# A change to a kernel

A Trainium2 kernel in raw Bass. Each change is traced through the code before it is run; then its result is given, and at the end why.

## The reference

~~~python
import numpy as np
import jax
import jax.numpy as jnp
def _softmax(x, axis=-1):
    return jax.nn.softmax(x, axis=axis)
def _gelu(x):
    return jax.nn.gelu(x, approximate=True)
def _silu(x):
    return jax.nn.silu(x)
def _sigmoid(x):
    return jax.nn.sigmoid(x)
def _layernorm(x, axis=-1, eps=1e-05):
    m = jnp.mean(x, axis=axis, keepdims=True)
    v = jnp.var(x, axis=axis, keepdims=True)
    return (x - m) / jnp.sqrt(v + eps)
def _scatter_add(tgt, idx, src, axis=0):
    return tgt.at[idx].add(src)
def _segment_sum(src, seg, n):
    return jax.ops.segment_sum(src, seg, n)
kernel_name = 'mk_adj_preln_d1_adj_r2_ccd68d'
def setup_inputs(seed: int=0):
    np.random.seed(seed)
    _w = jnp.asarray
    def _rec_inputs():
        import jax
        import jax.numpy as jnp
        _gk = jax.random.key(seed)
        x = -9.806e-05 + 1 * jax.random.normal(jax.random.fold_in(_gk, 1), (4096, 64), jnp.float32)
        _a = jax.random.bernoulli(jax.random.fold_in(_gk, 2), 0.00390625, (4096, 4096))
        _a = jnp.logical_or(_a, jnp.swapaxes(_a, -1, -2))
        _a = jnp.logical_or(_a, jnp.eye(4096, dtype=bool))
        _af = _a.astype(jnp.float32)
        adj = _af
        return (x, adj)
    x, adj = _rec_inputs()
    def _L0_gnn_setup():
        import jax, jax.numpy as jnp
        import numpy as np
        N, D_IN, D_OUT = (4096, 64, 64)
        MAX_NEIGH = 100
        DECAY = 0.5
        key = jax.random.key(seed)
        k1, k2, k3, k4 = jax.random.split(key, 4)
        stdv = 1.0 / np.sqrt(D_OUT)
        inputs = {'input': jax.random.normal(k1, (N, D_IN), dtype=jnp.float32), 'adj': jax.random.randint(k2, (N, N), 0, 2).astype(jnp.float32), 'weight': jax.random.uniform(k3, (D_IN, D_OUT), minval=-stdv, maxval=stdv, dtype=jnp.float32), 'bias': jax.random.uniform(k4, (D_OUT,), minval=-stdv, maxval=stdv, dtype=jnp.float32)}
        return inputs
    _L0_gnn_all = _L0_gnn_setup()
    _L0_gnn_in = {k: v for k, v in _L0_gnn_all.items() if k in ('weight', 'bias')}
    del _L0_gnn_all
    return {'x': x, 'adj': adj, 'L0_gnn_weight': _L0_gnn_in['weight'], 'L0_gnn_bias': _L0_gnn_in['bias']}
def reference(x, adj, L0_gnn_weight, L0_gnn_bias):
    import jax
    import jax.numpy as jnp
    def _L0_gnn_ref(input, adj, weight, bias):
        import jax, jax.numpy as jnp
        import numpy as np
        N, D_IN, D_OUT = (4096, 64, 64)
        MAX_NEIGH = 100
        DECAY = 0.5
        support = input @ weight
        mask = (adj != 0).astype(support.dtype)
        rank = jnp.cumsum(mask, axis=1)
        deg = rank[:, -1:]
        k = jnp.minimum(deg, float(MAX_NEIGH))
        pos = rank - (deg - k)
        w = mask * jnp.where(pos > 0, DECAY ** (k - pos), 0.0)
        out = w @ support + bias
        return out
    h = jnp.maximum(_layernorm(x, axis=-1), 0.0)
    x = x + _L0_gnn_ref(h, adj, L0_gnn_weight, L0_gnn_bias)
    return x
_drawn_inputs = setup_inputs
def setup_inputs(seed=0):
    import zlib
    import numpy as np
    out = dict(_drawn_inputs(seed))
    spreads = {}
    factors = {}
    for name, (base, spread) in spreads.items():
        noise = np.random.default_rng([zlib.crc32(name.encode()), seed]).standard_normal(out[name].shape)
        drawn = base * np.exp(spread * noise) if base else spread * noise
        out[name] = jnp.asarray(drawn.astype(out[name].dtype))
    for name, factor in factors.items():
        out[name] = (out[name] * factor).astype(out[name].dtype)
    return out
~~~

## The kernel

This version passes the check below.

~~~python
from contextlib import ExitStack
import concourse.bass as bass
from concourse import mybir
F32 = mybir.dt.float32
BF16 = mybir.dt.bfloat16
I16 = mybir.dt.int16
ALU = mybir.AluOpType
ACT = mybir.ActivationFunctionType
AX_X = mybir.AxisListType.X
P = 128
RT = 2
W = 124
CARRY = P - W
G3 = 3
PANEL_GROUPS = [3, 3, 3, 2]
PANELS = len(PANEL_GROUPS)
MAX_NEIGH = 100
EPS = 1e-5
EXP_BITS = 128
SHIFT = 127 - MAX_NEIGH
OFF = 8192.0
BITS0 = EXP_BITS * (MAX_NEIGH - OFF)
def gnn_layer(nc, x, adj, weight, bias, out):
    N, D = x.shape
    NT = N // P
    BI = RT * P
    NB = N // BI
    NC = (N - P) // W + 1
    NG = NC // G3
    NQ = NC - 1
    assert NQ * W + P == N and NG * G3 == NC and sum(PANEL_GROUPS) == NG and NQ % CARRY == 0 and NB % 2 == 0
    GW = G3 * W
    PW = max(PANEL_GROUPS) * GW + CARRY
    SP3 = 3 * D
    LAG = 4
    LC = NG + LAG
    LG = LC + 2
    KP = NQ // 2
    HALF = KP * W
    ST = KP + 1
    LN = [(0, KP // 2), (KP // 2, ST)]
    RUN = KP // 2
    XB = 4
    TOTALS = {3: (1, 9), 7: (9, 21)}
    group0 = [sum(PANEL_GROUPS[:q]) for q in range(PANELS)]
    panel_of = [q for q in range(PANELS) for _ in range(PANEL_GROUPS[q])]
    adj_v = adj.rearrange("(b t p) c -> b p t c", t=RT, p=P)
    out_v = out.rearrange("(b t p) d -> b p t d", t=RT, p=P)
    x_v = x.rearrange("(t p) d -> p t d", p=P)
    with ExitStack() as ctx:
        def sb(name, shape, dt):
            return ctx.enter_context(nc.sbuf_tensor(name, shape, dt))
        def psum(name, shape, dt):
            return ctx.enter_context(nc.psum_tensor(name, shape, dt))
        def sem(name):
            return ctx.enter_context(nc.semaphore(name))
        panel = sb("panel", [P, 2 * PANELS, RT, PW], F32)
        panel_hi = panel[:].rearrange("p q t c -> p (q t c)").bitcast(BF16).rearrange(
            "p (q t c h) -> p q t c h", q=2 * PANELS, t=RT, h=2)[:, :, :, :, 1]
        mask = sb("mask", [P, 2, NC, BI], BF16)
        right = sb("right", [P, 2, BI], BF16)
        wts = sb("wts", [P, NG, G3, BI], I16)
        wts_bf = wts[:].rearrange("p g k i -> p (g k i)").bitcast(BF16).rearrange(
            "p (g k i) -> p g k i", g=NG, k=G3)
        supp = sb("supp", [P, NC, 3, D], BF16)
        ident = sb("ident", [P, P], BF16)
        ident_f = sb("ident_f", [P, P], F32)
        tri = sb("tri", [P, P], BF16)
        tri_last = sb("tri_last", [P, P], BF16)
        ones = sb("ones", [P, P], BF16)
        left = sb("left", [P, 2 * NQ], BF16)
        wsb = sb("wsb", [P, 2, D], F32)
        bias_sb = sb("bias_sb", [P, D], F32)
        xs = sb("xs", [P, NT, D], F32)
        xb = sb("xb", [P, NT, D], F32)
        xr = sb("xr", [P, 2, ST, D], F32)
        xc = sb("xc", [P, 2, ST, D], F32)
        sq = sb("sq", [P, 2, ST, D], F32)
        hn = sb("hn", [P, ST, 2, D], F32)
        hT = sb("hT", [P, ST, P], F32)
        s_r = sb("s_r", [P, 2, RUN, 2, D], F32)
        stat = sb("stat", [P, 7, 2, ST], F32)
        root_of_0 = sb("root_of_0", [D, 1], F32)
        agg = sb("agg", [P, RT, SP3], F32)
        part = sb("part", [P, 2, RT, D], F32)
        res = sb("res", [P, RT, D], F32)
        ps_t = psum("ps_t", [P, 2, 1024], BF16)
        ps_c = psum("ps_c", [P, 2, 1024], F32)
        ps_o = psum("ps_o", [P, 512], F32)
        ps_r = psum("ps_r", [P, 512], F32)
        panel_in = [sem(f"panel_in{q}") for q in range(2 * PANELS)]
        xr_in = [sem(f"xr_in{g}") for g in range(2)]
        w_zero = sem("w_zero")
        x_in = [sem(f"x_in{g}") for g in range(XB)]
        w_in = sem("w_in")
        bias_in = sem("bias_in")
        consts = sem("consts")
        ln_step = sem("ln_step")
        ln_centred = sem("ln_centred")
        ln_mean = sem("ln_mean")
        ln_square = sem("ln_square")
        ln_var = sem("ln_var")
        ln_sqrt = sem("ln_sqrt")
        h_ready = sem("h_ready")
        h_turned = sem("h_turned")
        hT_ready = sem("hT_ready")
        s_product = sem("s_product")
        s_high = sem("s_high")
        s_rest = sem("s_rest")
        s_middle = sem("s_middle")
        s_ready = sem("s_ready")
        xb_ready = sem("xb_ready")
        turned = sem("turned")
        masked = sem("masked")
        totalled = sem("totalled")
        right_ready = sem("right_ready")
        right_in = sem("right_in")
        counted = sem("counted")
        weighed = sem("weighed")
        gathered = sem("gathered")
        agg_ready = sem("agg_ready")
        add_step = sem("add_step")
        res_ready = sem("res_ready")
        stored = sem("stored")
        CONSTS = 8
        FEATURES_AT = (5, 6)
        SUPPORT_AT = (8, 9, 10)
        REST_AT = (9, 11, 12)
        products = [(0, RUN), (RUN, RUN), (KP, 1)]
        def product(g):
            n = products[g][1]
            bank = ps_o[:, P:2 * P] if g == 2 else ps_c[:, g, :]
            return bank.rearrange("p (k a d) -> p k a d", a=2, d=D)[:, 0:n]
        def supp_part(g, i):
            k0, n = products[g]
            if g == 2:
                return supp[:, KP:NC:KP, i, :].rearrange("p (k a) d -> p k a d", k=1)
            return supp[:, 0:NQ, i, :].rearrange("p (a k) d -> p k a d", a=2)[:, k0:k0 + n]
        block = ctx.enter_context(nc.Block())
        @block.sync
        def _(sp):
            def load(b, q):
                slot, c0, n = b % 2 * PANELS + q, group0[q] * GW, PANEL_GROUPS[q] * GW + CARRY
                if b >= 2:
                    sp.wait_ge(turned, (b - 2) * NG + group0[q] + PANEL_GROUPS[q])
                if b == 2 and q == 0:
                    sp.wait_ge(right_in, 16)
                before = b * PANELS + q - 2
                if before >= 0:
                    sp.wait_ge(panel_in[before % (2 * PANELS)], (before // (2 * PANELS) + 1) * 16)
                sp.dma_start(panel[:, slot, :, 0:n], adj_v[b, :, :, c0:c0 + n]).then_inc(panel_in[slot], 16)
            def store(b):
                sp.wait_ge(res_ready, b + 1)
                sp.dma_start(out_v[b], res[:]).then_inc(stored, 16)
            for g in range(2):
                for a in range(2):
                    r0 = a * HALF + g * RUN * P
                    sp.dma_start(xr[:, a, g * RUN:(g + 1) * RUN, :],
                                 x[r0:r0 + RUN * P, :].rearrange("(p t) d -> p t d", p=P)).then_inc(xr_in[g], 16)
                    if g == 1:
                        r0 = (a + 1) * HALF
                        sp.dma_start(xr[:, a, KP, :], x[r0:r0 + P, :]).then_inc(xr_in[g], 16)
            for b in range(NB):
                if b % XB == 2:
                    t0, n = b // XB * NT // XB, NT // XB
                    sp.dma_start(xs[:, t0:t0 + n, :], x_v[:, t0:t0 + n, :]).then_inc(x_in[b // XB], 16)
                for q in range(PANELS):
                    load(b, q)
                    if q == 1 and b >= 4:
                        store(b - 4)
            for b in range(NB - 4, NB):
                store(b)
            sp.wait_ge(stored, 16 * NB)
        @block.gpsimd
        def _(pool):
            done = [0]
            def const(ins):
                done[0] += 1
                ins.then_inc(consts, 1)
                pool.wait_ge(consts, done[0])
            def select(dst, src, op, fill, base, step, channel):
                const(nc.gpsimd.affine_select(out=dst, in_=src, compare_op=op, fill=fill, base=base,
                                              pattern=[[step, dst.shape[1]]], channel_multiplier=channel))
            const(nc.gpsimd.memset(ones[:], 1.0))
            select(ident[:], ones[:], ALU.is_equal, 0.0, 0, -1, 1)
            select(tri_last[:], ones[:], ALU.is_gt, 0.0, 0, -1, 1)
            select(tri_last[:], tri_last[:], ALU.not_equal, -OFF, 0, -1, 1)
            select(tri[:], tri_last[:], ALU.is_gt, 0.0, W, -1, 0)
            select(left[:, 0:NQ], ones[:, 0:NQ], ALU.is_gt, 0.0, W, 0, -1)
            const(nc.gpsimd.memset(left[:, NQ:2 * NQ], 0.0))
            select(ident_f[:], ones[:], ALU.is_equal, 0.0, 0, -1, 1)
            t0, t1 = LN[1]
            pool.wait_ge(ln_mean, 1)
            nc.gpsimd.tensor_tensor(
                xc[:, :, t0:t1, :], xr[:, :, t0:t1, :],
                stat[:, 1, :, t0:t1].rearrange("p a (t e) -> p a t e", e=1).to_broadcast([P, 2, t1 - t0, D]),
                ALU.subtract).then_inc(ln_centred, 1)
            pool.dma_start(bias_sb[:], bias.partition_broadcast(P)).then_inc(bias_in, 16)
            pool.wait_ge(bias_in, 16)
            def finish(b, first):
                pool.wait_ge(agg_ready, b + 1)
                nc.gpsimd.tensor_tensor(part[:, 0], agg[:, :, 2 * D:3 * D], agg[:, :, D:2 * D],
                                        ALU.add).then_inc(add_step, 1)
                pool.wait_ge(add_step, b * 2 + 1)
                nc.gpsimd.tensor_tensor(part[:, 1], part[:, 0], agg[:, :, 0:D], ALU.add).then_inc(add_step, 1)
                pool.wait_ge(add_step, b * 2 + 2)
                if not first:
                    pool.wait_ge(stored, b * 16)
                nc.gpsimd.tensor_tensor(res[:], part[:, 1], xb[:, bass.ds(b * RT, RT), :],
                                        ALU.add).then_inc(res_ready, 1)
            for g in range(3):
                pool.wait_ge(s_middle, g + 1)
                nc.gpsimd.tensor_tensor(supp_part(g, 2), s_r[:, g % 2, 0:products[g][1]], supp_part(g, 1),
                                        ALU.subtract).then_inc(s_ready, 1)
            for g in range(XB):
                t0, n = g * NT // XB, NT // XB
                pool.wait_ge(x_in[g], 16)
                nc.gpsimd.tensor_tensor(
                    xb[:, t0:t0 + n, :], xs[:, t0:t0 + n, :],
                    bias_sb[:].rearrange("p (a d) -> p a d", a=1).to_broadcast([P, n, D]), ALU.add).then_inc(xb_ready, 1)
                pool.wait_ge(xb_ready, g + 1)
                if g == 0:
                    finish(0, True)
                with pool.Fori(g * NB // XB + (g == 0), (g + 1) * NB // XB) as b:
                    finish(b, False)
        @block.scalar
        def _(act):
            act.wait_ge(w_zero, 1)
            act.dma_start(wsb[0:D, 0, :], weight).then_inc(w_in, 16)
            act.dma_start(wsb[D:P, 1, :], weight).then_inc(w_in, 16)
            nc.scalar.activation(root_of_0[:], wsb[:, 1, 0:1][0:D], ACT.Sqrt)
            def square(g):
                t0, t1 = LN[g]
                act.wait_ge(ln_centred, g + 1)
                nc.scalar.activation(sq[:, :, t0:t1, :], xc[:, :, t0:t1, :], ACT.Square).then_inc(ln_square, 1)
            def root(g):
                t0, t1 = LN[g]
                act.wait_ge(ln_var, g + 1)
                nc.scalar.activation(stat[:, 3, :, t0:t1], stat[:, 2, :, t0:t1], ACT.Sqrt).then_inc(ln_sqrt, 1)
            def copy_h(g):
                act.wait_ge(h_turned, g + 1)
                t0 = g * RUN
                nc.scalar.copy(hT[:, t0:t0 + RUN, :].rearrange("d t p -> d (t p)").rearrange("d (p t) -> d t p", t=RUN),
                               ps_c[:, g, :].rearrange("d (t p) -> d t p", t=RUN)).then_inc(hT_ready, 1)
                if g == 1:
                    nc.scalar.copy(hT[:, KP, :], ps_o[:, 0:P]).then_inc(hT_ready, 1)
            def high(g):
                act.wait_ge(s_product, g + 1)
                nc.scalar.mul(supp_part(g, 0), product(g), 2.0 ** SHIFT).then_inc(s_high, 1)
            def middle(g):
                n = products[g][1]
                act.wait_ge(s_rest, 2 * (g + 1))
                nc.scalar.copy(supp_part(g, 1), s_r[:, g % 2, 0:n]).then_inc(s_middle, 1)
            def spread(k, par):
                act.wait_ge(right_ready, k + 1)
                act.dma_start(mask[W:P, par, 0:NQ, :], right[:, par, :]).then_inc(right_in, 16)
            square(0)
            square(1)
            root(0)
            root(1)
            copy_h(0)
            copy_h(1)
            high(0)
            high(1)
            middle(0)
            high(2)
            spread(0, 0)
            middle(1)
            middle(2)
            def weigh(k, v, first):
                act.wait_ge(counted, k * NG + v + 1)
                if not first:
                    act.wait_ge(gathered, (k - 1) * NG + v + 1)
                nc.scalar.activation(wts[:, v].rearrange("p k i -> p (k i)"), ps_c[:, (k_par[0] * NG + v) % 2, 0:G3 * BI],
                                     ACT.Relu, bias=BITS0, scale=-float(EXP_BITS)).then_inc(weighed, 1)
            k_par = [0]
            def steps(k, par, n):
                for v in range(NG):
                    if v == 1 and n >= 2:
                        spread(k - 1, 1 - par)
                    j = v - LC % NG
                    back = 1 + (j < 0)
                    if n >= back:
                        k_par[0] = (par + back) % 2
                        weigh(k - back, j % NG, n == back)
            steps(0, 0, 0)
            steps(1, 1, 1)
            steps(2, 0, 2)
            steps(3, 1, 3)
            with act.Fori(2, NB // 2) as m:
                steps(m * 2, 0, 3)
                steps(m * 2 + 1, 1, 3)
            spread(NB - 1, 1)
            for j in range(NG - LC % NG, NG):
                k_par[0] = 0
                weigh(NB - 2, j, False)
            for j in range(NG):
                k_par[0] = 1
                weigh(NB - 1, j, False)
        @block.vector
        def _(dve):
            done = [0]
            def link(ins):
                done[0] += 1
                ins.then_inc(ln_step, 1)
                dve.wait_ge(ln_step, done[0])
            def stage1(k, par, v, n):
                dve.wait_ge(turned, k * NG + v + 1)
                if n >= 2:
                    dve.wait_ge(counted, (k - 2) * NG + v + 1)
                nc.vector.tensor_scalar(mask[:, par, G3 * v:G3 * v + G3, :].rearrange("p k i -> p (k i)"),
                                        ps_t[:, (par * NG + v) % 2, 0:G3 * BI], 0.0, None,
                                        ALU.not_equal).then_inc(masked, 1)
            def take_right(k, par, n):
                dve.wait_ge(totalled, k + 1)
                if n >= 2:
                    dve.wait_ge(right_in, (k - 1) * 16)
                nc.vector.tensor_copy(right[:, par, :], ps_r[:, 0:BI]).then_inc(right_ready, 1)
            def collect(k, n):
                dve.wait_ge(gathered, (k + 1) * NG)
                if n >= 1:
                    dve.wait_ge(add_step, k * 2)
                nc.vector.tensor_copy(agg[:].rearrange("p t d -> p (t d)"), ps_o[:, 0:RT * SP3]).then_inc(agg_ready, 1)
            def rest_after(step):
                for g in range(3):
                    if REST_AT[g] == step:
                        rest(g)
            def steps(k, par, n):
                for v in range(NG):
                    if v == LG % NG and n >= 2:
                        collect(k - 2, n - 2)
                    stage1(k, par, v, n)
                    if v == 0 and n >= 1:
                        take_right(k - 1, 1 - par, n - 1)
                    if n == 1:
                        rest_after(NG + v)
            def rows(a, g):
                return a[:, :, LN[g][0]:LN[g][1], :]
            def col(i, g):
                return stat[:, i, :, LN[g][0]:LN[g][1]]
            def wide(i, g):
                t0, t1 = LN[g]
                return col(i, g).rearrange("p a (t e) -> p a t e", e=1).to_broadcast([P, 2, t1 - t0, D])
            def centre(g):
                dve.wait_ge(xr_in[g], 32 * (g + 1))
                link(nc.vector.tensor_reduce(col(0, g), rows(xr, g), AX_X, ALU.add))
                mean = nc.vector.tensor_scalar(col(1, g), col(0, g), 1.0 / D, None, ALU.mult)
                if g == 1:
                    mean.then_inc(ln_mean, 1)
                else:
                    link(mean)
                    nc.vector.tensor_tensor(rows(xc, g), rows(xr, g), wide(1, g), ALU.subtract).then_inc(ln_centred, 1)
            def variance(g):
                dve.wait_ge(ln_square, g + 1)
                link(nc.vector.tensor_reduce(col(5, g), rows(sq, g), AX_X, ALU.add))
                nc.vector.tensor_scalar(col(2, g), col(5, g), 1.0 / D, EPS, ALU.mult, ALU.add).then_inc(ln_var, 1)
            def normalise(g):
                dve.wait_ge(ln_sqrt, g + 1)
                link(nc.vector.reciprocal(col(4, g), col(3, g)))
                link(nc.vector.tensor_tensor(col(0, g), col(4, g), col(4, g), ALU.mult))
                link(nc.vector.tensor_tensor(col(5, g), col(0, g), col(2, g), ALU.mult))
                link(nc.vector.tensor_scalar(col(0, g), col(5, g), -0.5, 1.5, ALU.mult, ALU.add))
                link(nc.vector.tensor_tensor(col(6, g), col(0, g), col(4, g), ALU.mult))
                for a in range(2):
                    nc.vector.scalar_tensor_tensor(
                        out=hn[:, LN[g][0]:LN[g][1], a, :], in0=rows(xc, g)[:, a], scalar=0.0, in1=wide(6, g)[:, a],
                        op0=ALU.max, op1=ALU.mult).then_inc(h_ready, 1)
            def rest(g):
                n = products[g][1]
                dve.wait_ge(s_high, g + 1)
                if g == 2:
                    dve.wait_ge(s_ready, 1)
                for a in range(2):
                    nc.vector.scalar_tensor_tensor(out=s_r[:, g % 2, 0:n, a], in0=product(g)[:, :, a],
                                                   scalar=2.0 ** SHIFT, in1=supp_part(g, 0)[:, :, a], op0=ALU.mult,
                                                   op1=ALU.subtract).then_inc(s_rest, 1)
            nc.vector.memset(wsb[:], 0.0).then_inc(w_zero, 1)
            centre(0)
            centre(1)
            variance(0)
            stage1(0, 0, 0, 0)
            normalise(0)
            variance(1)
            stage1(0, 0, 1, 0)
            normalise(1)
            for v in range(2, NG):
                stage1(0, 0, v, 0)
                rest_after(v)
            steps(1, 1, 1)
            steps(2, 0, 2)
            steps(3, 1, 3)
            with dve.Fori(2, NB // 2) as m:
                steps(m * 2, 0, 4)
                steps(m * 2 + 1, 1, 4)
            take_right(NB - 1, 1, 3)
            collect(NB - 2, 3)
            collect(NB - 1, 3)
        @block.tensor
        def _(pe):
            def turn(k, par, v, n):
                q = panel_of[v]
                slot = par * PANELS + q
                if v == group0[q]:
                    pe.wait_ge(panel_in[slot], (k // 2 + 1) * 16 if isinstance(k, int) else (k_half[0] + 1) * 16)
                if n >= 1 or v >= 2:
                    pe.wait_ge(masked, k * NG + v - 1)
                for i in range(G3):
                    c = (v - group0[q]) * G3 + i
                    for t in range(RT):
                        ins = nc.tensor.transpose(ps_t[:, (par * NG + v) % 2, (i * RT + t) * P:(i * RT + t + 1) * P],
                                                  panel_hi[:, slot, t, c * W:c * W + P], ident[:])
                ins.then_inc(turned, 1)
            def totals(k, par, c0, c1, n):
                pe.wait_ge(masked, k * NG + (c1 - 1) // G3 + 1)
                if c0 == 1 and n >= 1:
                    pe.wait_ge(right_ready, k)
                for c in range(c0, c1):
                    r = c % CARRY * NQ
                    ones_left = ones[:, 0:NQ] if c == NQ else left[:, NQ - c:2 * NQ - c]
                    ins = nc.tensor.matmul(ps_r[r:r + NQ, 0:BI], ones_left, mask[:, par, c, :],
                                           start=(c <= CARRY), stop=(c > NQ - CARRY))
                if c1 == NC:
                    ins.then_inc(totalled, 1)
            def count(k, par, v):
                if v == 0:
                    pe.wait_ge(right_in, (k + 1) * 16)
                if not (isinstance(k, int) and k == 0 and v < 2):
                    pe.wait_ge(weighed, k * NG + v - 1)
                if isinstance(k, int) and k == 0 and v == 0:
                    pe.wait_ge(s_rest, 6)
                c, out_c = G3 * v, ps_c[:, (par * NG + v) % 2, :]
                flat = mask[:, par, c:c + G3, :].rearrange("p k i -> p (k i)")
                nc.tensor.matmul(out_c[:, 0:2 * BI], tri[:], flat[:, 0:2 * BI], start=True, stop=True)
                nc.tensor.matmul(out_c[:, 2 * BI:3 * BI], tri_last[:] if v == NG - 1 else tri[:],
                                 flat[:, 2 * BI:3 * BI], start=True, stop=True).then_inc(counted, 1)
            def gather(k, par, v, n):
                pe.wait_ge(weighed, k * NG + v + 1)
                if v == 0 and n >= 1:
                    pe.wait_ge(agg_ready, k)
                if n == 0 and k == 0:
                    pe.wait_ge(s_ready, 1 if G3 * (v + 1) <= RUN else 3)
                for i in range(G3):
                    c = G3 * v + i
                    for t in range(RT):
                        ins = nc.tensor.matmul(ps_o[:, t * SP3:(t + 1) * SP3], wts_bf[:, v, i, t * P:(t + 1) * P],
                                               supp[:, c, :, :].rearrange("p k d -> p (k d)"),
                                               start=(c == 0 and t == 0), stop=(c == NC - 1),
                                               skip_group_check=True)
                ins.then_inc(gathered, 1)
            k_half = [0]
            def stage2(k, par, n, v):
                for lag, what in ((LC, "count"), (LG, "gather")):
                    j = v - lag % NG
                    back = lag // NG + (j < 0)
                    if n < back:
                        continue
                    if what == "count":
                        count(k - back, (par + back) % 2, j % NG)
                    else:
                        gather(k - back, (par + back) % 2, j % NG, n - back)
            def features(g):
                pe.wait_ge(h_ready, 2 * (g + 1))
                for t in range(RUN):
                    ins = nc.tensor.transpose(ps_c[:, g, t * P:(t + 1) * P],
                                              hn[:, g * RUN + t, :, :].rearrange("p a d -> p (a d)"), ident_f[:])
                if g == 1:
                    ins = nc.tensor.transpose(ps_o[:, 0:P], hn[:, KP, :, :].rearrange("p a d -> p (a d)"), ident_f[:])
                ins.then_inc(h_turned, 1)
            def support(g):
                k0, n = products[g]
                pe.wait_ge(hT_ready, min(2 * g + 1, 3))
                if g == 0:
                    pe.wait_ge(w_in, 32)
                flat = hT[:].rearrange("d t p -> d (t p)")
                for i in range(n):
                    r = KP * P if g == 2 else (k0 + i) * W
                    ins = nc.tensor.matmul(product(g)[:, i].rearrange("p a d -> p (a d)"), flat[:, r:r + P],
                                           wsb[:].rearrange("p a d -> p (a d)"), start=True, stop=True)
                ins.then_inc(s_product, 1)
            def steps(k, par, n):
                for v in range(NG):
                    turn(k, par, v, n)
                    if n <= 1:
                        prologue(n * NG + v)
                    if v == 0 and n >= 1:
                        totals(k - 1, 1 - par, 21, NC, n - 1)
                    if v in TOTALS:
                        totals(k, par, *TOTALS[v], n)
                    stage2(k, par, n, v)
            def prologue(step):
                for g in range(2):
                    if FEATURES_AT[g] == step:
                        features(g)
                for g in range(3):
                    if SUPPORT_AT[g] == step:
                        support(g)
            pe.wait_ge(consts, CONSTS)
            steps(0, 0, 0)
            steps(1, 1, 1)
            steps(2, 0, 2)
            steps(3, 1, 3)
            with pe.Fori(2, NB // 2) as m:
                k_half[0] = m
                steps(m * 2, 0, 4)
                steps(m * 2 + 1, 1, 4)
            totals(NB - 1, 1, 21, NC, 3)
            for v in range(LG):
                if v < LC:
                    j = v - LC % NG
                    count(NB - 1 - (j < 0), 1 - (j < 0), j % NG)
                j = v - LG % NG
                gather(NB - 1 - (j < 0), 1 - (j < 0), j % NG, 3)
_INS = ["x", "adj", "L0_gnn_weight", "L0_gnn_bias"]
def kernel(**inputs):
    import numpy as _np
    import concourse.bacc as _bacc
    from concourse import mybir as _mybir
    from concourse.bass_utils import run_bass_kernel_spmd as _run
    nc = _bacc.Bacc("TRN2", target_bir_lowering=False, num_devices=1)
    arrays, args = {}, []
    for name in _INS:
        a = _np.ascontiguousarray(inputs[name])
        arrays[f"in_{name}_dram"] = a
        args.append(nc.dram_tensor(f"in_{name}_dram", a.shape, _mybir.dt.from_np(a.dtype), kind="ExternalInput").ap())
    shape = arrays["in_x_dram"].shape
    args.append(nc.dram_tensor("out_0_dram", shape, _mybir.dt.float32, kind="ExternalOutput").ap())
    gnn_layer(nc, *args)
    r = _run(nc, [arrays], core_ids=[0])
    return r.results[0]["out_0_dram"]
~~~

## The check

Each version is built for the chip and then run in the instruction-level simulator with its race detector on. The run must end, and the outputs must be finite and agree with the reference within bounds. A version can fail by a data race, a semaphore race, a deadlock, NaN or inf, wrong values, a read of memory that it has not written, or a refusal by the build. The simulator fills memory that was never written with NaN and refuses most reads of bytes that still belong to an earlier tile.

## Change 1, to the kernel above

~~~diff
--- before.py
+++ after.py
@@ -38,8 +38,8 @@
     KP = NQ // 2
     HALF = KP * W
     ST = KP + 1
-    LN = [(0, KP // 2), (KP // 2, ST)]
     RUN = KP // 2
+    HW = RUN * P
     XB = 4
     TOTALS = {3: (1, 9), 7: (9, 21)}
     group0 = [sum(PANEL_GROUPS[:q]) for q in range(PANELS)]
@@ -73,13 +73,14 @@
         bias_sb = sb("bias_sb", [P, D], F32)
         xs = sb("xs", [P, NT, D], F32)
         xb = sb("xb", [P, NT, D], F32)
-        xr = sb("xr", [P, 2, ST, D], F32)
-        xc = sb("xc", [P, 2, ST, D], F32)
-        sq = sb("sq", [P, 2, ST, D], F32)
-        hn = sb("hn", [P, ST, 2, D], F32)
-        hT = sb("hT", [P, ST, P], F32)
-        s_r = sb("s_r", [P, 2, RUN, 2, D], F32)
-        stat = sb("stat", [P, 7, 2, ST], F32)
+        xr = sb("xr", [P, ST, 2, D], F32)
+        xT = sb("xT", [P, ST * P], F32)
+        hT = sb("hT", [P, ST * P], F32)
+        sqT = sb("sqT", [P, ST * P], F32)
+        s_r = sb("s_r", [P, 3, RUN, 2, D], F32)
+        stat = sb("stat", [P, 6, 2 * ST], F32)
+        centre = sb("centre", [P, P], F32)
+        average = sb("average", [P, 2], F32)
         root_of_0 = sb("root_of_0", [D, 1], F32)
         agg = sb("agg", [P, RT, SP3], F32)
         part = sb("part", [P, 2, RT, D], F32)
@@ -96,15 +97,15 @@
         bias_in = sem("bias_in")
         consts = sem("consts")
         ln_step = sem("ln_step")
-        ln_centred = sem("ln_centred")
-        ln_mean = sem("ln_mean")
-        ln_square = sem("ln_square")
+        x_turned = sem("x_turned")
+        xT_ready = sem("xT_ready")
+        x_centred = sem("x_centred")
+        h_ready = sem("h_ready")
+        squared = sem("squared")
         ln_var = sem("ln_var")
         ln_sqrt = sem("ln_sqrt")
-        h_ready = sem("h_ready")
-        h_turned = sem("h_turned")
-        hT_ready = sem("hT_ready")
         s_product = sem("s_product")
+        s_scaled = sem("s_scaled")
         s_high = sem("s_high")
         s_rest = sem("s_rest")
         s_middle = sem("s_middle")
@@ -122,19 +123,29 @@
         add_step = sem("add_step")
         res_ready = sem("res_ready")
         stored = sem("stored")
-        CONSTS = 8
-        FEATURES_AT = (5, 6)
-        SUPPORT_AT = (8, 9, 10)
-        REST_AT = (9, 11, 12)
+        CONSTS_X = 9
+        CONSTS = 15
+        SUPPORT_AT = (0, 1, 1)
+        SCALE_AT = 3
+        REST_AT = (5, 6, 7)
         products = [(0, RUN), (RUN, RUN), (KP, 1)]
         def product(g):
             n = products[g][1]
-            bank = ps_o[:, P:2 * P] if g == 2 else ps_c[:, g, :]
+            bank = ps_o[:, 2 * P:3 * P] if g == 2 else ps_c[:, g, :]
             return bank.rearrange("p (k a d) -> p k a d", a=2, d=D)[:, 0:n]
+        def sides(g):
+            return slice(0, 2) if g < 2 else slice(1, 2)
+        def exact(g):
+            return s_r[:, g, 0:products[g][1], sides(g)]
+        def part_of(a, g):
+            return a[:, g * HW:(g + 1) * HW] if g < 2 else a[:, KP * P:ST * P]
+        def centred(g):
+            return ps_c[:, g, :] if g < 2 else ps_o[:, P:2 * P]
+        variances = ps_o[:, 3 * P:3 * P + 2 * ST]
         def supp_part(g, i):
             k0, n = products[g]
             if g == 2:
-                return supp[:, KP:NC:KP, i, :].rearrange("p (k a) d -> p k a d", k=1)
+                return supp[:, NQ:NC, i, :].rearrange("p (k a) d -> p k a d", k=1)
             return supp[:, 0:NQ, i, :].rearrange("p (a k) d -> p k a d", a=2)[:, k0:k0 + n]
         block = ctx.enter_context(nc.Block())
         @block.sync
@@ -155,11 +166,11 @@
             for g in range(2):
                 for a in range(2):
                     r0 = a * HALF + g * RUN * P
-                    sp.dma_start(xr[:, a, g * RUN:(g + 1) * RUN, :],
+                    sp.dma_start(xr[:, g * RUN:(g + 1) * RUN, a, :],
                                  x[r0:r0 + RUN * P, :].rearrange("(p t) d -> p t d", p=P)).then_inc(xr_in[g], 16)
                     if g == 1:
                         r0 = (a + 1) * HALF
-                        sp.dma_start(xr[:, a, KP, :], x[r0:r0 + P, :]).then_inc(xr_in[g], 16)
+                        sp.dma_start(xr[:, KP, a, :], x[r0:r0 + P, :]).then_inc(xr_in[g], 16)
             for b in range(NB):
                 if b % XB == 2:
                     t0, n = b // XB * NT // XB, NT // XB
@@ -182,19 +193,19 @@
                 const(nc.gpsimd.affine_select(out=dst, in_=src, compare_op=op, fill=fill, base=base,
                                               pattern=[[step, dst.shape[1]]], channel_multiplier=channel))
             const(nc.gpsimd.memset(ones[:], 1.0))
+            select(ident_f[:], ones[:], ALU.is_equal, 0.0, 0, -1, 1)
+            const(nc.gpsimd.memset(centre[:], 0.0))
+            const(nc.gpsimd.memset(average[:], 0.0))
+            for a in range(2):
+                const(nc.gpsimd.memset(centre[a * D:(a + 1) * D, a * D:(a + 1) * D], -1.0 / D))
+                const(nc.gpsimd.memset(average[a * D:(a + 1) * D, a:a + 1], 1.0 / D))
+            select(centre[:], centre[:], ALU.not_equal, 1.0 - 1.0 / D, 0, -1, 1)
             select(ident[:], ones[:], ALU.is_equal, 0.0, 0, -1, 1)
             select(tri_last[:], ones[:], ALU.is_gt, 0.0, 0, -1, 1)
             select(tri_last[:], tri_last[:], ALU.not_equal, -OFF, 0, -1, 1)
             select(tri[:], tri_last[:], ALU.is_gt, 0.0, W, -1, 0)
             select(left[:, 0:NQ], ones[:, 0:NQ], ALU.is_gt, 0.0, W, 0, -1)
             const(nc.gpsimd.memset(left[:, NQ:2 * NQ], 0.0))
-            select(ident_f[:], ones[:], ALU.is_equal, 0.0, 0, -1, 1)
-            t0, t1 = LN[1]
-            pool.wait_ge(ln_mean, 1)
-            nc.gpsimd.tensor_tensor(
-                xc[:, :, t0:t1, :], xr[:, :, t0:t1, :],
-                stat[:, 1, :, t0:t1].rearrange("p a (t e) -> p a t e", e=1).to_broadcast([P, 2, t1 - t0, D]),
-                ALU.subtract).then_inc(ln_centred, 1)
             pool.dma_start(bias_sb[:], bias.partition_broadcast(P)).then_inc(bias_in, 16)
             pool.wait_ge(bias_in, 16)
             def finish(b, first):
@@ -210,7 +221,7 @@
                                         ALU.add).then_inc(res_ready, 1)
             for g in range(3):
                 pool.wait_ge(s_middle, g + 1)
-                nc.gpsimd.tensor_tensor(supp_part(g, 2), s_r[:, g % 2, 0:products[g][1]], supp_part(g, 1),
+                nc.gpsimd.tensor_tensor(supp_part(g, 2), exact(g), supp_part(g, 1),
                                         ALU.subtract).then_inc(s_ready, 1)
             for g in range(XB):
                 t0, n = g * NT // XB, NT // XB
@@ -229,43 +240,38 @@
             act.dma_start(wsb[0:D, 0, :], weight).then_inc(w_in, 16)
             act.dma_start(wsb[D:P, 1, :], weight).then_inc(w_in, 16)
             nc.scalar.activation(root_of_0[:], wsb[:, 1, 0:1][0:D], ACT.Sqrt)
+            def copy_x(g):
+                act.wait_ge(x_turned, g + 1)
+                nc.scalar.copy(part_of(xT, g).rearrange("d (p t) -> d t p", t=RUN),
+                               ps_c[:, g, :].rearrange("d (t p) -> d t p", t=RUN)).then_inc(xT_ready, 1)
+                if g == 1:
+                    nc.scalar.copy(part_of(xT, 2), ps_o[:, 0:P]).then_inc(xT_ready, 1)
             def square(g):
-                t0, t1 = LN[g]
-                act.wait_ge(ln_centred, g + 1)
-                nc.scalar.activation(sq[:, :, t0:t1, :], xc[:, :, t0:t1, :], ACT.Square).then_inc(ln_square, 1)
-            def root(g):
-                t0, t1 = LN[g]
-                act.wait_ge(ln_var, g + 1)
-                nc.scalar.activation(stat[:, 3, :, t0:t1], stat[:, 2, :, t0:t1], ACT.Sqrt).then_inc(ln_sqrt, 1)
-            def copy_h(g):
-                act.wait_ge(h_turned, g + 1)
-                t0 = g * RUN
-                nc.scalar.copy(hT[:, t0:t0 + RUN, :].rearrange("d t p -> d (t p)").rearrange("d (p t) -> d t p", t=RUN),
-                               ps_c[:, g, :].rearrange("d (t p) -> d t p", t=RUN)).then_inc(hT_ready, 1)
-                if g == 1:
-                    nc.scalar.copy(hT[:, KP, :], ps_o[:, 0:P]).then_inc(hT_ready, 1)
+                act.wait_ge(h_ready, g + 1)
+                nc.scalar.activation(part_of(sqT, g), centred(g), ACT.Square).then_inc(squared, 1)
+            def root():
+                act.wait_ge(ln_var, 1)
+                nc.scalar.activation(stat[:, 1, :], stat[:, 0, :], ACT.Sqrt).then_inc(ln_sqrt, 1)
             def high(g):
-                act.wait_ge(s_product, g + 1)
-                nc.scalar.mul(supp_part(g, 0), product(g), 2.0 ** SHIFT).then_inc(s_high, 1)
+                act.wait_ge(s_scaled, g + 1)
+                nc.scalar.copy(supp_part(g, 0), exact(g)).then_inc(s_high, 1)
             def middle(g):
-                n = products[g][1]
-                act.wait_ge(s_rest, 2 * (g + 1))
-                nc.scalar.copy(supp_part(g, 1), s_r[:, g % 2, 0:n]).then_inc(s_middle, 1)
+                act.wait_ge(s_rest, g + 1)
+                nc.scalar.copy(supp_part(g, 1), exact(g)).then_inc(s_middle, 1)
             def spread(k, par):
                 act.wait_ge(right_ready, k + 1)
                 act.dma_start(mask[W:P, par, 0:NQ, :], right[:, par, :]).then_inc(right_in, 16)
-            square(0)
-            square(1)
-            root(0)
-            root(1)
-            copy_h(0)
-            copy_h(1)
+            copy_x(0)
+            copy_x(1)
+            for g in range(3):
+                square(g)
+            root()
             high(0)
             high(1)
             middle(0)
             high(2)
+            middle(1)
             spread(0, 0)
-            middle(1)
             middle(2)
             def weigh(k, v, first):
                 act.wait_ge(counted, k * NG + v + 1)
@@ -334,57 +340,42 @@
                         take_right(k - 1, 1 - par, n - 1)
                     if n == 1:
                         rest_after(NG + v)
-            def rows(a, g):
-                return a[:, :, LN[g][0]:LN[g][1], :]
-            def col(i, g):
-                return stat[:, i, :, LN[g][0]:LN[g][1]]
-            def wide(i, g):
-                t0, t1 = LN[g]
-                return col(i, g).rearrange("p a (t e) -> p a t e", e=1).to_broadcast([P, 2, t1 - t0, D])
-            def centre(g):
-                dve.wait_ge(xr_in[g], 32 * (g + 1))
-                link(nc.vector.tensor_reduce(col(0, g), rows(xr, g), AX_X, ALU.add))
-                mean = nc.vector.tensor_scalar(col(1, g), col(0, g), 1.0 / D, None, ALU.mult)
-                if g == 1:
-                    mean.then_inc(ln_mean, 1)
-                else:
-                    link(mean)
-                    nc.vector.tensor_tensor(rows(xc, g), rows(xr, g), wide(1, g), ALU.subtract).then_inc(ln_centred, 1)
-            def variance(g):
-                dve.wait_ge(ln_square, g + 1)
-                link(nc.vector.tensor_reduce(col(5, g), rows(sq, g), AX_X, ALU.add))
-                nc.vector.tensor_scalar(col(2, g), col(5, g), 1.0 / D, EPS, ALU.mult, ALU.add).then_inc(ln_var, 1)
-            def normalise(g):
-                dve.wait_ge(ln_sqrt, g + 1)
-                link(nc.vector.reciprocal(col(4, g), col(3, g)))
-                link(nc.vector.tensor_tensor(col(0, g), col(4, g), col(4, g), ALU.mult))
-                link(nc.vector.tensor_tensor(col(5, g), col(0, g), col(2, g), ALU.mult))
-                link(nc.vector.tensor_scalar(col(0, g), col(5, g), -0.5, 1.5, ALU.mult, ALU.add))
-                link(nc.vector.tensor_tensor(col(6, g), col(0, g), col(4, g), ALU.mult))
-                for a in range(2):
-                    nc.vector.scalar_tensor_tensor(
-                        out=hn[:, LN[g][0]:LN[g][1], a, :], in0=rows(xc, g)[:, a], scalar=0.0, in1=wide(6, g)[:, a],
-                        op0=ALU.max, op1=ALU.mult).then_inc(h_ready, 1)
+            def rectify(g):
+                dve.wait_ge(x_centred, g + 1)
+                nc.vector.tensor_scalar(part_of(hT, g), centred(g), 0.0, None, ALU.max).then_inc(h_ready, 1)
+            def scale_rows():
+                dve.wait_ge(s_product, 3)
+                nc.vector.tensor_scalar(stat[:, 0, :], variances, 1.0, EPS, ALU.mult, ALU.add).then_inc(ln_var, 1)
+                dve.wait_ge(ln_sqrt, 1)
+                link(nc.vector.reciprocal(stat[:, 2, :], stat[:, 1, :]))
+                link(nc.vector.tensor_tensor(stat[:, 3, :], stat[:, 2, :], stat[:, 2, :], ALU.mult))
+                link(nc.vector.tensor_tensor(stat[:, 4, :], stat[:, 3, :], stat[:, 0, :], ALU.mult))
+                link(nc.vector.tensor_scalar(stat[:, 3, :], stat[:, 4, :], -0.5 * 2.0 ** SHIFT, 1.5 * 2.0 ** SHIFT,
+                                             ALU.mult, ALU.add))
+                link(nc.vector.tensor_tensor(stat[:, 5, :], stat[:, 3, :], stat[:, 2, :], ALU.mult))
+            def scale(g):
+                k0, n = products[g]
+                factors = stat[:, 5, 2 * k0:2 * (k0 + n)].rearrange("p (k a e) -> p k a e", a=2, e=1)
+                for a in range(sides(g).start, 2):
+                    ins = nc.vector.tensor_tensor(s_r[:, g, 0:n, a], product(g)[:, :, a],
+                                                  factors[:, :, a].to_broadcast([P, n, D]), ALU.mult)
+                ins.then_inc(s_scaled, 1)
             def rest(g):
-                n = products[g][1]
                 dve.wait_ge(s_high, g + 1)
-                if g == 2:
-                    dve.wait_ge(s_ready, 1)
-                for a in range(2):
-                    nc.vector.scalar_tensor_tensor(out=s_r[:, g % 2, 0:n, a], in0=product(g)[:, :, a],
-                                                   scalar=2.0 ** SHIFT, in1=supp_part(g, 0)[:, :, a], op0=ALU.mult,
-                                                   op1=ALU.subtract).then_inc(s_rest, 1)
+                for a in range(exact(g).shape[2]):
+                    ins = nc.vector.tensor_tensor(exact(g)[:, :, a], exact(g)[:, :, a], supp_part(g, 0)[:, :, a],
+                                                  ALU.subtract)
+                ins.then_inc(s_rest, 1)
             nc.vector.memset(wsb[:], 0.0).then_inc(w_zero, 1)
-            centre(0)
-            centre(1)
-            variance(0)
-            stage1(0, 0, 0, 0)
-            normalise(0)
-            variance(1)
-            stage1(0, 0, 1, 0)
-            normalise(1)
-            for v in range(2, NG):
+            rectify(0)
+            rectify(1)
+            rectify(2)
+            for v in range(NG):
                 stage1(0, 0, v, 0)
+                if v == SCALE_AT:
+                    scale_rows()
+                    for g in range(3):
+                        scale(g)
                 rest_after(v)
             steps(1, 1, 1)
             steps(2, 0, 2)
@@ -427,7 +418,7 @@
                 if not (isinstance(k, int) and k == 0 and v < 2):
                     pe.wait_ge(weighed, k * NG + v - 1)
                 if isinstance(k, int) and k == 0 and v == 0:
-                    pe.wait_ge(s_rest, 6)
+                    pe.wait_ge(s_scaled, 3)
                 c, out_c = G3 * v, ps_c[:, (par * NG + v) % 2, :]
                 flat = mask[:, par, c:c + G3, :].rearrange("p k i -> p (k i)")
                 nc.tensor.matmul(out_c[:, 0:2 * BI], tri[:], flat[:, 0:2 * BI], start=True, stop=True)
@@ -458,24 +449,31 @@
                         count(k - back, (par + back) % 2, j % NG)
                     else:
                         gather(k - back, (par + back) % 2, j % NG, n - back)
-            def features(g):
-                pe.wait_ge(h_ready, 2 * (g + 1))
+            def turn_x(g):
+                pe.wait_ge(xr_in[g], 32 * (g + 1))
                 for t in range(RUN):
-                    ins = nc.tensor.transpose(ps_c[:, g, t * P:(t + 1) * P],
-                                              hn[:, g * RUN + t, :, :].rearrange("p a d -> p (a d)"), ident_f[:])
+                    ins = nc.tensor.transpose(ps_c[:, g, t * P:(t + 1) * P], xr[:, g * RUN + t, :, :].rearrange("p a d -> p (a d)"), ident_f[:])
                 if g == 1:
-                    ins = nc.tensor.transpose(ps_o[:, 0:P], hn[:, KP, :, :].rearrange("p a d -> p (a d)"), ident_f[:])
-                ins.then_inc(h_turned, 1)
+                    ins = nc.tensor.transpose(ps_o[:, 0:P], xr[:, KP, :, :].rearrange("p a d -> p (a d)"), ident_f[:])
+                ins.then_inc(x_turned, 1)
+            def centre_x(g):
+                pe.wait_ge(xT_ready, g + 1)
+                whole, n = part_of(xT, g), min(512, part_of(xT, g).shape[1])
+                for i in range(whole.shape[1] // n):
+                    ins = nc.tensor.matmul(centred(g)[:, i * n:(i + 1) * n], centre[:], whole[:, i * n:(i + 1) * n],
+                                           start=True, stop=True)
+                ins.then_inc(x_centred, 1)
             def support(g):
                 k0, n = products[g]
-                pe.wait_ge(hT_ready, min(2 * g + 1, 3))
                 if g == 0:
+                    pe.wait_ge(squared, 3)
                     pe.wait_ge(w_in, 32)
-                flat = hT[:].rearrange("d t p -> d (t p)")
                 for i in range(n):
                     r = KP * P if g == 2 else (k0 + i) * W
-                    ins = nc.tensor.matmul(product(g)[:, i].rearrange("p a d -> p (a d)"), flat[:, r:r + P],
-                                           wsb[:].rearrange("p a d -> p (a d)"), start=True, stop=True)
+                    nc.tensor.matmul(product(g)[:, i].rearrange("p a d -> p (a d)"), hT[:, r:r + P],
+                                     wsb[:].rearrange("p a d -> p (a d)"), start=True, stop=True)
+                    ins = nc.tensor.matmul(variances[:, 2 * (k0 + i):2 * (k0 + i + 1)], sqT[:, r:r + P], average[:],
+                                           start=True, stop=True)
                 ins.then_inc(s_product, 1)
             def steps(k, par, n):
                 for v in range(NG):
@@ -488,12 +486,14 @@
                         totals(k, par, *TOTALS[v], n)
                     stage2(k, par, n, v)
             def prologue(step):
-                for g in range(2):
-                    if FEATURES_AT[g] == step:
-                        features(g)
                 for g in range(3):
                     if SUPPORT_AT[g] == step:
                         support(g)
+            pe.wait_ge(consts, CONSTS_X)
+            turn_x(0)
+            turn_x(1)
+            for g in range(3):
+                centre_x(g)
             pe.wait_ge(consts, CONSTS)
             steps(0, 0, 0)
             steps(1, 1, 1)
~~~

### Trace

1. The diff, in order.
   - Constants: `LN` goes, `HW` = 1024 arrives.
   - Buffers: `xr` becomes [P,17,2,64]; `xT`, `hT`, `sqT` are [P,2176]; `s_r` gets 3 slots; `stat` becomes [P,6,34]; `centre` and `average` are new.
   - Five semaphores go and five come.
   - Helpers: `product(2)` moves to ps_o 256:384, `centred(2)` takes 128:256, `variances` 384:418; `supp_part(2)` covers chunk 32 only.
   - sync: the `xr` destinations change.
   - gpsimd: constants are reordered and extended, the mean subtraction goes.
   - scalar: `copy_x`, `square`, `root`, `high`, `middle`; `spread(0, 0)` follows `middle(1)`.
   - vector: `rectify`, `scale_rows`, `scale`, `rest`.
   - tensor: `turn_x`, `centre_x`, `support`; `count` waits on `s_scaled`.

2. Numbers: NC=33, NG=11, NQ=32, KP=16, ST=17, RUN=8, NB=16. For SBUF, `xc`, `sq` and `hn` are replaced by `xT` and `sqT`: -8704 bytes. `s_r` adds 4096, `stat` loses 136, `centre` and `average` add 520. The net is about 4.2 KB less than the kernel that fits, so space is no issue.

3. Do the constant counts match? `ones` 1, `ident_f` 2, two memsets 4, four block memsets 8, the select on `centre` 9: `CONSTS_X = 9`. Then `ident` 10, `tri_last` 11 and 12, `tri` 13, `left` 14 and 15: `CONSTS = 15`. Each `const` waits for its own count, so the in-place select reads landed bytes. `centre` holds 1-1/64 on the diagonal, -1/64 elsewhere in its 64-block, 0 across blocks, which is the mean subtraction.

4. Rows to columns. `xr[:, g*8+t, a]` holds row a*1984 + g*1024 + p*8 + t. Transposition puts (a d) on partitions and t*128+p on columns; `copy_x` writes column p*8+t. So column r of part 0 or 1 is row a*1984+r. Chunk k=7 reads 868:996, k=8 reads 992:1120 and k=15 reads 1860:1988, all below 2048. Part 2 is 2048:2176, whose a=1 side is rows 3968:4096, chunk 32. `supp_part(2)` is [P,1,1,64], and `exact(2)` takes `slice(1, 2)`, also [P,1,1,64]. Chunk 16 comes from k=0, a=1 of group 0, so all 33 chunks are written.

5. First PSUM phase. `turn_x(0)` waits xr_in[0] ≥ 32 (two DMAs), `turn_x(1)` xr_in[1] ≥ 64 (four). `copy_x(0)` reads the first two ps_c banks; `centre_x(0)` rewrites them after xT_ready 1, while `copy_x(1)` is in the other two. `centre_x(1)` needs 2, and by then the scalar engine can only be copying ps_o; `centre_x(2)` needs 3, after that copy. Matmuls are 512 columns, one bank each.

6. Do vector and scalar reads meet in a bank? `rectify(g)` reads `centred(g)` and raises `h_ready`; `square(g)` waits `h_ready` g+1. The vector engine is then at group g+1, in other banks. The Trainium skill states that two engines on one bank and quadrant collide even read against read; `act.wait_ge(h_ready, g + 1)` removes that case.

7. `support(0)` writes ps_c 0 and also `variances` in ps_o, where `centred(2)` still lies. It first does `pe.wait_ge(squared, 3)`. square(2) follows rectify(2), so both readers have finished, and `hT` and `sqT` are complete. Variance columns are 0:16, 16:32, 32:34, filling all 34 that `scale_rows` reads. Every matmul is its own start/stop group, so clearing bits elsewhere in the bank loses no sum.

8. Arithmetic. The matmul of `sqT` with `average` gives the variance per row and side. The scale is positive, so it commutes with the max. With r = 1/sqrt(v), column 5 becomes r(1.5 - 0.5 r²v)·2^27, keeping the former shift. Row 3 is overwritten only after the linked read of row 3. Each `scale` reads one PSUM tensor and a broadcast SBUF one, which is legal; factor shape [P,n,1] broadcasts to [P,n,64].

9. `scale(0)` issues two instructions and only the second increments. Can `high(0)` read side a=0 too early? The Trainium skill calls the VectorE queue strict FIFO, and says that the next op does not start before the pipe has emptied; the first write therefore precedes the second op's completion. The stale-read warning concerns a following read on the same engine with no wait, whereas this reader waits on a later op's completion. `rest` has the same form.

10. `exact(g)` reuse: `high` reads it and raises `s_high`; `rest` waits on that before subtracting in place; `middle` waits `s_rest` g+1; the gpsimd subtraction waits `s_middle`. Three slots mean no group overwrites another, so dropping the `s_ready` wait in `rest(2)` costs nothing.

11. What now guards the products? `count(0,0,0)` overwrites ps_c 0 behind `pe.wait_ge(s_scaled, 3)`, after every `scale` read. `rest` no longer reads PSUM. The first `gather` writes ps_o after `weighed` 1, hence after `counted` 1, hence after s_scaled 3, so `product(2)` and `variances` have been read. Gathers v=0,1 use chunks 0 to 5 with s_ready 1; from v=2 they wait for 3.

12. Deadlock question. PE passes `support` at steps 0 and 1, then turn v=2 waits masked 1, which the vector engine supplies after `rectify(2)`. At v=3 it enters `scale_rows`, needing s_product 3, already issued at step 1. `root` supplies ln_sqrt. `rest` 0, 1, 2 fall at v=5, 6, 7; the scalar order high 0, high 1, middle 0, high 2, middle 1 needs s_scaled 1 to 3 and s_rest 1, 2, all from that first pass. `spread(0, 0)` needs right_ready 1 from `steps(1, 1, 1)`; that is reached after rest(2), which needs only s_high 3, issued before `spread`. `middle(2)` follows. No cycle appears.

13. Remaining: the `xr` loads have all 64 partition columns of both sides written before `turn_x`. gpsimd touches SBUF only; every two-input vector op starts at partition 0. `support` reads `average` and `wsb` after CONSTS_X and w_in 32.

14. Weighing: no fault found. The riskiest access is `support(0)` writing ps_o beside `centred(2)`, closed by `pe.wait_ge(squared, 3)`; next is the single increment per pair in `scale`, closed by in-order vector execution. The forecast is that the version should pass.

Verdict before the run: it passes the check (chance of passing: 84 in 100).

### Result

The version passed the check.

## Why change 1 passed

A near version failed with a data race:

~~~text
PsumBankConflict: PSUM bank conflict (core 0): Activation READ(ps_c) and the earlier DVE READ(ps_c) both use PSUM bank 2, partitions 0-31, and nothing orders them: the earlier instruction is DVE instruction #2 and engine Activation is only synchronized with DVE instructions through #1.
Prior Instruction I-785 : DVE TensorScalarPtr wait:S[x_centred]>=1 out=[dt.float32@hT_set:[[2176, 128], [1, 1024]]] in=[dt.float32@ps_c_set:[[2048, 128], [1, 1024]], 0] op0=AluOpType.max reverse0=False op1=AluOpType.bypass reverse1=False apply_transpose=False is_tensor_scalar_addr=False is_scalar_tensor_tensor=False is_tensor_tensor_scan=False negate_second_output=False  update:S[h_ready]++1
[cut]
~~~

From that version to this one (the hunks that bear on the fault; 5 others are left out):

~~~diff
--- before.py
+++ after.py
@@ -244,5 +248,5 @@
                     nc.scalar.copy(part_of(xT, 2), ps_o[:, 0:P]).then_inc(xT_ready, 1)
             def square(g):
-                act.wait_ge(x_centred, g + 1)
+                act.wait_ge(h_ready, g + 1)
                 nc.scalar.activation(part_of(sqT, g), centred(g), ACT.Square).then_inc(squared, 1)
             def root():
@@ -467,7 +466,6 @@
             def support(g):
                 k0, n = products[g]
-                pe.wait_ge(h_ready, (1, 2, 3)[g])
-                pe.wait_ge(squared, (1, 2, 3)[g])
                 if g == 0:
+                    pe.wait_ge(squared, 3)
                     pe.wait_ge(w_in, 32)
                 for i in range(n):
~~~

The rule, on a skill page and enforced by the message, is that two engines may not use one PSUM bank and quadrant together, even when both only read.

The easiest break was the pair that reads `centred(g)`: `rectify` on the vector engine and `square` on the scalar engine. `act.wait_ge(h_ready, g + 1)` orders them, since `h_ready` is raised by the `rectify(g)` instruction itself.

In the near version `square` waited on `x_centred`, which releases both readers at once. The message names DVE instruction #2, a max from ps_c into hT waiting `x_centred>=1`. That is `rectify(0)`, after the `wsb` memset as #1. The Activation instruction is cut, but a ps_c read in bank 2 that is synchronized only through #1 is likely `square(0)`. Bank 2 fits: `ps_t` fills banks 0 and 1, and `ps_c` starts at 2.

The same edit closes a neighbouring place. `support(0)` writes `variances` into the `ps_o` bank where `centred(2)` is also read. The near version let it start at `h_ready` 1 and `squared` 1; now `pe.wait_ge(squared, 3)` holds it behind `square(2)`, which itself follows `rectify(2)`. A failure at that second place is not run.

The trace in hindsight. Step 6 decided it, and step 7 closed the write beside `centred(2)`.

Step 5, "can only be copying ps_o": after `xT_ready` 2 the scalar engine may also be in `square(0)`, reading banks 2 and 3 while `centre_x(1)` writes 4 and 5.

Step 6, "then at group g+1": the vector engine may be further on, in `rectify(2)` or `stage1`, still in other banks.

Step 9, "does not start before the pipe has emptied": the VectorE page says an op that is not held starts earlier, and calls the DRAIN no visibility fence. The single increment per pair passes the simulator; the chip is not run.

Step 13, "gpsimd touches SBUF only": its bias DMA also reads DRAM.

Step 5, "Matmuls are 512 columns": that holds for `centre_x(0)` and `centre_x(1)`; the one of `centre_x(2)` has 128 columns, still in one bank.

The other counts hold.

To carry over. When two engines are made to read the same PSUM bank, check that one waits on the other's completion and not merely on the producer's. Also check that a later write elsewhere in that bank waits for the last of both readers.
